# A change to a kernel

A Trainium2 kernel in raw Bass. Each change is traced through the code before it is run; then its result is given, and at the end why.

## The inputs

From the reference program:

~~~python
kernel_name = 'mk_seq_preln_d1_jaxref_r4_d8db09'
~~~

The reference program's inputs, by name, type and shape:

~~~text
L0_attn_x: float32 [8, 1024, 512]
L0_attn_W_to_kv: float32 [128, 512]
L0_attn_W_compress: float32 [64, 128]
L0_attn_ln_gamma: float32 [64]
L0_attn_ln_beta: float32 [64]
L0_attn_W_q_comp: float32 [64, 64]
L0_attn_W_kv_comp: float32 [128, 64]
L0_attn_W_comp2lat: float32 [128, 64]
L0_attn_W_out_res: float32 [512, 128]
L0_attn_b_out_res: float32 [512]
L0_ffn_W1: float32 [2048, 512]
L0_ffn_W2: float32 [512, 2048]
L0_ffn_W3: float32 [2048, 512]
~~~

## The kernel

This version passes the check below. Parts that the changes do not touch are left out, as marked.

~~~python
from collections import namedtuple
from contextlib import ExitStack
import numpy as np
import concourse.bass as bass
from concourse import mybir
F32 = mybir.dt.float32
F32R = mybir.dt.float32r
F16 = mybir.dt.float16
BF16 = mybir.dt.bfloat16
I32 = mybir.dt.int32
ALU = mybir.AluOpType
ACT = mybir.ActivationFunctionType
# ... lines 13 to 15 left out
NH = 16
# ... lines 17 to 22 left out
WFORM = (0, 4, 5, 1, 2, 6, 3)
# ... lines 24 to 37 left out
SUMS_AT = 12
# ... lines 39 to 48 left out
def pt_no(a, t):
    return 32 * (tile_no(a, t) - 8)
def tile_slot(a, t):
    return TILE0 + (6 + 2 * (a % 2)) * t
def end_slot(a):
    return tile_slot(a, 3) + 7
# ... lines 55 to 61 stand in the diff
    return k
def xload_no(s, i):
    return 32 * ((3, 2, 2)[i % 3] * (s - 1) + i // 3 + 1)
def d_no(q, t):
    return 8 * q + t + 1
def norm2_slots(a):
# ... lines 68 to 71 left out
        self.engine, self.known = engine, {}
    def wait_ge(self, sem, value):
        if self.known.get(sem, 0) < value:
            self.engine.wait_ge(sem, value)
            self.known[sem] = value
# ... lines 77 to 79 left out
    def mark(self, instruction):
        instruction.then_inc(self.sem, 1)
        self.n += 1
        return self.n
    def after(self, n):
        self.waits.wait_ge(self.sem, n)
def build_kernel(nc, x, xT, w13, w13t, w2, small, cst, tab, wscr, w2scr, w2tmp, out):
    with ExitStack() as ctx:
# ... lines 88 to 95 left out
        WS = sb("WS", [128, 2, 2, 7, 256], F16)
        XF = sb("XF", [128, 2, 7, 1024], F16)
        XS = sb("XS", [128, 2, 4, 512], F32)
# ... lines 99 to 102 left out
        SH = sb("SH", [128, 2, 512], F32)
# ... lines 104 to 127 left out
        st = sb("st", [128, 208], F32)
        sti = sb("sti", [128, 80], I32)
        afs = sb("afs", [128, 80], F32)
        pbias = sb("pbias", [128, 2], F32)
        XY = ctx.enter_context(nc.psum_tensor("XY", [128, 1024], F32))
        PF = ctx.enter_context(nc.psum_tensor("PF", [128, 4, 512], F32))
        PD = ctx.enter_context(nc.psum_tensor("PD", [128, 2, 512], F32))
        X, Y = XY[:, 0:512], XY[:, 512:1024]
# ... lines 136 to 141 stand in the diff
        flat = ring[:, :, :].rearrange("p a b -> p (a b)")
        R, wsm = flat[:, 4096:6144], flat[:, 6144:8192]
        wf = R[:, 576:832].rearrange("p (i c) -> p i c", i=2)
        wg = R[:, 832:1088].rearrange("p (i c) -> p i c", i=2)
        WcF, WcF2 = (b.rearrange("p (k c) -> p k c", k=4) for b in (R[:, 1600:1856], wsm[:, WCT:WCT + 256]))
# ... lines 147 to 152 left out
        xs = (wsm[:, 0:512], half[:, 6144:7168].bitcast(F32), SH[:, 0, :], hd)
# ... lines 154 to 168 left out
        def col1(a, t, i):
            c = (64, 192)[a] + 4 * t + i
            return st[:, c:c + 1]
# ... lines 172 to 174 left out
        def vt(a):
            return XL2[:, :] if a == 1 else Q[:, :]
        def lat(a, i):
            return banks(a)[1].rearrange("p (t c) -> p t c", t=4)[:, :, 64 * i:64 * i + 64]
        def conv_no(a, k):
# ... lines 180 to 185 stand in the diff
        ones16 = cs[:, ONE16:ONE16 + 1].bitcast(BF16)[:, 0:1]
        idd, msk = cs[:, IDD:IDD + 64], cs[:, MSK:MSK + 128]
        gam, bet = wsm[:, GB:GB + 1], wsm[:, GB + 1:GB + 2]
        def colt(T, i):
            c = 64 + 8 * (T % 2) + i
            return st[:, c:c + 1]
        def xsrc(a, k):
            if a in (1, 3):
                return XS[:, 1, k, :]
# ... lines 195 to 215 left out
        def xquarter(s, half, k):
            if s == 0:
                return XS[:, half, 2 * k:2 * k + 2, :].rearrange("p f (t c) -> p f t c", t=4)
            return XS[:, half, :, k * 256:(k + 1) * 256]
# ... lines 220 to 240 left out
        d_small, d_cst, d_tab, d_had = sem("d_small"), sem("d_cst"), sem("d_tab"), sem("d_had")
# ... lines 242 to 253 left out
        p_fm, p_wb, p_g2 = sem("p_fm"), sem("p_wb"), sem("p_g2")
        p_gu, p_d = sem("p_gu"), sem("p_d")
        a_xh, a_wc, a_wf, a_id, a_cT, a_c0, a_wph = (sem(f"a_{s}") for s in ("xh", "wc", "wf", "id", "cT", "c0", "wph"))
        a_nm, a_VT, a_kh, a_k2, a_k3, a_qh, a_m = (sem(f"a_{s}") for s in ("nm", "VT", "kh", "k2", "k3", "qh", "m"))
        a_ex, a_ph, a_PT, a_ol, a_xn = sem("a_ex"), sem("a_ph"), sem("a_PT"), sem("a_ol"), sem("a_xn")
        a_fe, a_sq, a_w2, a_sc, a_wh, a_xf = (sem(f"a_{s}") for s in ("fe", "sq", "w2", "sc", "wh", "xf"))
        a_cb, a_p5, a_sb, a_sc2, a_hi = (sem(f"a_{s}") for s in ("cb", "p5", "silB", "silC", "hi"))
        v_step = sem("v_step")
# ... lines 262 to 265 left out
        v_mx, v_pl, v_ri, v_oh, v_o, v_x2, v_xs = (sem(f"v_{s}") for s in ("mx", "pl", "ri", "oh", "o", "x2", "xs"))
        v_sc1, v_g2, v_s2, v_w2, v_wl = (sem(f"v_{s}") for s in ("sc1", "g2", "s2", "w2", "wl"))
        v_t, v_xf = sem("v_t"), sem("v_xf")
# ... lines 269 to 273 left out
        def _(sp):
            w = Waits(sp)
            def load_x(a):
                if tenant(a):
                    w.wait_ge(d_out[home(a, 0) // 4], 64 * tenant(a))
                elif a == 4:
                    w.wait_ge(a_wh, wform_no(NH - 1, 1))
                    w.wait_ge(v_wl, wform_no(NH - 1, 1))
                    w.wait_ge(p_wb, NH)
                elif a >= 2:
# ... lines 284 to 288 left out
            def load_xT(a, k):
# ... lines 290 to 293 left out
                elif a == 3:
                    w.wait_ge(v_xf, xf_no(0, 6))
                elif a == 2 and k < 2:
                    w.wait_ge(p_cp, tile_no(0, 1))
                elif a == 2 and k == 3:
# ... lines 299 to 328 left out
            def store_forms(h):
                w.wait_ge(a_wh, wform_no(h, 1))
                w.wait_ge(v_wl, wform_no(h, 1))
                sp.dma_start(wscr[h], WS[:, h % 2].rearrange("p a b c -> p (a b c)")).then_inc(d_wst[h % 2], 16)
            def load_forms(k):
# ... lines 334 to 336 left out
                w.wait_ge(p_gu, gu_no(k - 2, 6))
                sp.dma_start(WS[:, h % 2].rearrange("p a b c -> p (a b c)"), wscr[h]).then_inc(d_wld[h % 2], 16)
# ... lines 339 to 355 left out
            def load_form(s, i):
                w.wait_ge(p_gu, gu_no(NH * s - 1, i))
# ... lines 358 to 459 left out
        def _(pe):
# ... lines 461 to 527 left out
            def pv(a, t):
# ... lines 529 to 532 left out
                for s in range(ns):
                    for h in range(2):
                        i = pe.matmul(X[:, 0:128], V[:, s, :], PT[:, h, s * 128:(s + 1) * 128],
# ... lines 536 to 538 left out
            def outp(a, t):
# ... lines 540 to 543 left out
                pe.matmul(Y, oh[:, :], Mh[:, :], start=True, stop=False)
                pe.matmul(Y, ol[:, :], Ml[:, :], start=False, stop=True).then_inc(p_op, 1)
# ... lines 546 to 567 left out
            def cproj1(a, k):
# ... lines 569 to 574 left out
                elif k == 0 and a:
# ... lines 576 to 610 left out
                w.wait_ge(v_o, tile_no(a, t))
                w.wait_ge(a_ol, tile_no(a, t))
                w.wait_ge(v_M, 1)
                w.wait_ge(a_m, 4)
                pe.matmul(f.P, f.oh[:, :], Mh[:, :], start=True, stop=False)
                pe.matmul(f.P, f.ol[:, :], Ml[:, :], start=False, stop=True).then_inc(p_op, 1)
# ... lines 617 to 626 stand in the diff
                xfree = yfree = (a_xn, 8)
            def hadamard(i, free=None):
                if free:
                    w.wait_ge(*free)
                elif i >= 2:
                    w.wait_ge(a_fe, i - 1)
                if i in (8, 9):
                    w.wait_ge(a_sc, i - 7)
                w.wait_ge(d_w2[i // 4], 16)
                w.wait_ge(d_cst, 16)
# ... lines 637 to 644 stand in the diff
                w.wait_ge(d_had, 16)
                pe.matmul((G, U)[i % 2], had, W2R[i // 4 % 2][:, i % 4 * 512:(i % 4 + 1) * 512], start=True, stop=True).then_inc(p_fm, 1)
            def scale_rows(h, bank=None, free=None):
                nonlocal yfree
                w.wait_ge(g_dg, 2 * h + 2)
                w.wait_ge(d_cst, 16)
                w.wait_ge(*(free or yfree))
                b = Y if bank is None else bank
                pe.matmul(b[:, 0:256], ones16.broadcast_to([128, 128]), dg[:, :], start=True, stop=True).then_inc(p_wb, 1)
                if bank is None:
# ... lines 655 to 662 stand in the diff
                if k == 1:
                    w.wait_ge(v_xf, xf_no(s, i))
                elif h == 0:
                    w.wait_ge(d_XF[i % 3], xload_no(s, i))
                if i == 0:
                    if s == 0:
                        w.wait_ge(a_wh, wform_no(h, 1))
                        w.wait_ge(v_wl, wform_no(h, 1))
# ... lines 671 to 681 left out
                for j in range(2):
                    wh, wl = (WS[:, k % 2, m, WFORM[i], j * 128:(j + 1) * 128] for m in range(2))
                    th, tl = (XF[:, m, i, :].rearrange("p (t f c) -> p f t c", t=4, f=2)[:, j] for m in range(2))
                    pe.matmul(bank, wh, th, start=i < 2 and j == 0, stop=False, skip_group_check=True)
                    pe.matmul(bank, wh, tl, start=False, stop=False, skip_group_check=True)
                    m = pe.matmul(bank, wl, th, start=False, stop=j == 1, skip_group_check=True)
                m.then_inc(p_gu, 1)
# ... lines 689 to 695 stand in the diff
                    m = pe.matmul(PF[:, bank, :], wl, th, start=False, stop=j == 1, skip_group_check=True)
                return m
            def first_step(j):
                w.wait_ge(a_wh, wform_no(0, 1))
# ... lines 700 to 706 stand in the diff
                    block_product(2, 0, 7, True)
                    m = block_product(2, 1, 5, False)
                else:
                    m = block_product(3, 3, 5, False)
                m.then_inc(p_gu, 1)
            def down(i):
# ... lines 713 to 724 left out
                for j in (2 * half, 2 * half + 1):
                    th, tl = (H[:, q % 2, j, m, t * 128:(t + 1) * 128] for m in range(2))
                    wh, wl = (W2S[:, q % 2, j, m, :] for m in range(2))
                    pe.matmul(PD[:, t % 2, :], th, wh, start=j == 0, stop=False)
                    pe.matmul(PD[:, t % 2, :], th, wl, start=False, stop=False)
                    m = pe.matmul(PD[:, t % 2, :], tl, wh, start=False, stop=j == 3)
# ... lines 731 to 733 left out
            for k in range(4):
                m = pe.matmul(G[:, k * 64:(k + 1) * 64], R[:, k * 128:(k + 1) * 128], R[:, 512:576], start=True, stop=True)
            m.then_inc(p_cm, 1)
            w.wait_ge(v_wf, 6)
            for i in range(2):
                m = pe.matmul(X[:, i:i + 1], wf[0:64, i, :], bet[0:64, :], start=True, stop=True)
# ... lines 740 to 743 left out
            pe.matmul(U[0:64, :], wsm[:, WCL:WCL + 64], R[:, 0:512], start=True, stop=True).then_inc(p_m, 1)
# ... lines 745 to 747 left out
            pe.matmul(G, wsm[0:64, WV:WV + 128], R[0:64, 1088:1600], start=True, stop=True).then_inc(p_m, 1)
            cproj1(0, 3)
            w.wait_ge(a_m, 2)
            pe.matmul(U, bet[0:64, :].broadcast_to([64, 128]), R[0:64, 0:512], start=True, stop=True).then_inc(p_m, 1)
# ... lines 752 to 783 left out
            scale_rows(0, G, (a_fe, 7))
# ... lines 785 to 791 left out
            scale_rows(1, U, (a_fe, 8))
# ... lines 793 to 816 left out
            pv1(1, 3, 1)
            outp1(1, 2)
            w.wait_ge(a_fe, NH)
            xtrans1(0, 0)
            outp1(1, 3)
# ... lines 822 to 827 stand in the diff
            xtrans1(1, 2)
            xtrans1(1, 3)
            for k in range(NK):
                s, h = divmod(k, NH)
# ... lines 832 to 838 stand in the diff
                    f = 7 * h + i
                    if s + 1 < NS:
                        for c, slot in slots(s, f):
                            attention(2 * s + 2 + c, slot)
                    if s == 0 and f in SCALE_AT:
                        scale_rows(SCALE_AT[f])
                    if k == SUMS_AT // 7 and i == SUMS_AT % 7:
# ... lines 846 to 851 left out
        def _(ac):
            w = Waits(ac)
            def conv(a, k):
# ... lines 855 to 857 left out
                ac.activation(xparts(a, k)[0], xsrc(a, k), ACT.Copy).then_inc(a_xh, 1)
            def latent(a):
# ... lines 860 to 862 left out
                if a > 2 and a % 2 == 0:
                    w.wait_ge(p_gu, gu_no(NH * (a // 2 - 1), 6))
                n = 64 if a < PLAIN else 128
                ac.activation(work(a)[2][0:n, :], banks(a)[0][0:n, :], ACT.Copy).then_inc(a_cT, 1)
            def latent2(a):
# ... lines 868 to 870 left out
                ac.activation(work(a)[0].rearrange("p (t c) -> p t c", t=4), lat(a, 0), ACT.Copy).then_inc(a_c0, 1)
            def values(a):
# ... lines 873 to 876 left out
                ac.activation(vt(a), banks(a)[0].bitcast(F16)[:, 0:512], ACT.Copy, scale=1.0 / 256).then_inc(a_VT, 1)
            def rope_k(a):
# ... lines 879 to 884 left out
                ac.activation(h, p[0:64, 0:512], ACT.Copy).then_inc(a_kh, 1)
                w.wait_ge(a_kh, one(a))
                ac.activation(Kh[64:128, pos:pos + 512], h.bitcast(F32), ACT.Copy).then_inc(a_k2, 1)
            def keys_low(a):
                pos = a % 2 * 512
                w.wait_ge(v_K, one(a))
                ac.activation(Kl[0:64, pos:pos + 512], Kl[64:128, pos:pos + 512].bitcast(F32), ACT.Copy).then_inc(a_k3, 1)
            def rope_q(a):
# ... lines 893 to 896 left out
                ac.activation(Q[64:128, :], p[64:128, 0:512], ACT.Copy).then_inc(a_qh, 1)
            def exps(a, t):
# ... lines 899 to 902 left out
                ac.activation(PB[:, 0:width], XY[:, 0:width], ACT.Exp, bias=colt(T - 1, 0), scale=0.125,
# ... lines 904 to 906 left out
                for s, e in cuts(width):
                    ac.activation(Ph[:, s:e], PB[:, s:e], ACT.Copy, scale=4096.0).then_inc(a_ph, 1)
            def parts_o(a, t, h, l):
                w.wait_ge(v_oh, tile_no(a, t))
                ac.activation(l[0:64, :], h[0:64, :].bitcast(F32), ACT.Copy).then_inc(a_ol, 1)
# ... lines 912 to 931 left out
            def norms(h, i):
                w.wait_ge(d_n[h % 7], 16 * (h // 7 + 1))
                c = 96 + i * 16 + h
                r = norm_row(h)[:, i * 512:(i + 1) * 512]
                ac.activation(r, r, ACT.Square, accum_out=st[:, c:c + 1]).then_inc(a_nm, 1)
            def exps1(a, t):
# ... lines 938 to 942 left out
                ac.activation(f.E[:, 0:width], f.S[:, 0:width], ACT.Exp, bias=col1(a, t, 0), scale=0.125,
                              accum_out=col1(a, t, 1)).then_inc(a_ex, 1)
            def trans1(a, t, g):
# ... lines 946 to 949 left out
                ac.activation(f.PT[g][:, 0:k], f.T[:, 0:k], ACT.Copy).then_inc(a_PT, 1)
            def parts_o1(a, t):
                f = own(a, t)
                w.wait_ge(v_oh, tile_no(a, t))
                ac.activation(f.ol[0:64, :], f.oh[0:64, :].bitcast(F32), ACT.Copy).then_inc(a_ol, 1)
# ... lines 955 to 961 stand in the diff
                if q:
                    w.wait_ge(a_sq, q)
                ac.activation(junk[:, 0:2048], W2R[q], ACT.Square, accum_out=afs[:, 66 + q:67 + q]).then_inc(a_sq, 1)
            def hadamard(i):
                w.wait_ge(p_fm, i + 1)
                w.wait_ge(a_sq, i // 4 + 1)
                ac.activation(W2R[i // 4][:, i % 4 * 512:(i % 4 + 1) * 512], (G, U)[i % 2], ACT.Copy).then_inc(a_fe, 1)
            def split2(i):
                j = SJ[i]
                w.wait_ge(p_fm, NH + i + 1)
                w.wait_ge(v_s2, 1)
                if i >= 8:
                    w.wait_ge(d_w2st[j // 4 % 2], 16)
                ac.activation(W2S[:, j // 4 % 2, j % 4, 0, :], (G, U)[i % 2], ACT.Copy, scale=afs[:, 32 + j:33 + j]).then_inc(a_w2, 1)
            def scale_rows(h):
                w.wait_ge(p_wb, h + 1)
                w.wait_ge(g_wm, 2 * h)
# ... lines 979 to 990 stand in the diff
                f = slice(0, 4) if part == 0 else slice(4, 7)
                ac.activation(WS[:, h % 2, 0, f, :], WF[:, f, :], ACT.Copy).then_inc(a_wh, 1)
            def tokens_high(s, i):
                rows = v_xs if s else a_xn
                if i in (0, 3):
                    w.wait_ge(rows, tile_no(2 * s, 3))
# ... lines 997 to 1003 stand in the diff
                        w.wait_ge(p_gu, gu_no(0, 5))
                elif i >= 3:
                    w.wait_ge(d_XF[i % 3], xload_no(s, i - 3))
                elif i == 0:
                    w.wait_ge(d_PT, pt_no(2 * s + 1, 3))
                elif i == 1:
                    w.wait_ge(p_pv, group_no(2 * s + 1, 3, 1))
                else:
                    w.wait_ge(*taken(2 * s + 1))
                ac.activation(xpart(s, i, 0), xblock(s, i), ACT.Copy).then_inc(a_xf, 1)
            def copy_b(k):
                w.wait_ge(p_gu, gu_no(k, 0))
                w.wait_ge(v_hA, k)
                ac.activation(PF[:, 1 - k % 2, :], PF[:, k % 2, :], ACT.Copy).then_inc(a_cb, 1)
            def copy_p5(k):
                w.wait_ge(p_gu, gu_no(k, 1))
                if k > 1:
# ... lines 1021 to 1027 stand in the diff
                else:
                    w.wait_ge(p_xt, 8)
                ac.activation(SH[:, i, :], PF[:, (1 - k % 2, 2)[i], :], ACT.Silu, scale=afs[:, k % NH:k % NH + 1]).then_inc((a_sb, a_sc2)[i], 1)
            def high(k):
                q = k // 4
                w.wait_ge(v_hA, k + 1)
# ... lines 1034 to 1038 left out
                ac.activation(H[:, q % 2, k % 4, 0, :], SH[:, :, :].rearrange("p i c -> p (i c)"), ACT.Copy).then_inc(a_hi, 1)
            w.wait_ge(p_cm, 1)
            ac.activation(WcF, G[:, 0:256].rearrange("p (k c) -> p k c", k=4), ACT.Copy).then_inc(a_wf, 1)
            w.wait_ge(d_cst, 16)
            ac.activation(id16[:, :], idn, ACT.Copy).then_inc(a_id, 1)
            w.wait_ge(v_wg, 1)
            ac.activation(Wph[:, :, :], wg, ACT.Copy).then_inc(a_wph, 1)
            w.wait_ge(a_wf, 1)
            ac.activation(Wc[:, :, 0:64], WcF, ACT.Copy).then_inc(a_wc, 1)
            w.wait_ge(p_m, 1)
            ac.activation(R[0:64, 1088:1600], U[0:64, :], ACT.Copy).then_inc(a_m, 1)
            w.wait_ge(p_m, 2)
            ac.activation(R[:, 0:512], G, ACT.Copy).then_inc(a_m, 1)
            w.wait_ge(v_wf, 6)
            ac.activation(WcF2, WcF, ACT.Copy).then_inc(a_wf, 1)
# ... lines 1054 to 1056 left out
            square2(0)
# ... lines 1058 to 1060 left out
            square2(1)
# ... lines 1062 to 1065 left out
            norms(0, 0)
            norms(0, 1)
            norms(1, 0)
            keys_low(0)
            hadamard(3)
            norms(1, 1)
            norms(2, 0)
            norms(2, 1)
            norms(3, 0)
            norms(3, 1)
# ... lines 1076 to 1089 left out
            ac.activation(Mh[:, :], R[:, 576:1088], ACT.Copy).then_inc(a_m, 1)
            ac.activation(Ml[64:128, :], R[64:128, 576:1088], ACT.Copy).then_inc(a_m, 1)
# ... lines 1092 to 1099 left out
            norms(4, 0)
            parts_o1(0, 3)
            norms(4, 1)
            trans1(1, 0, 0)
            square2(2)
            hadamard(8)
            trans1(1, 0, 1)
            scale_rows(1)
            norms(5, 0)
# ... lines 1109 to 1120 stand in the diff
            hadamard(11)
            norms(7, 1)
            trans1(1, 1, 0)
            norms(8, 0)
            hadamard(12)
            norms(8, 1)
# ... lines 1127 to 1132 stand in the diff
            hadamard(14)
            trans1(1, 2, 1)
            parts_o1(1, 1)
# ... lines 1136 to 1160 stand in the diff
            tokens_high(0, 5)
            silu(0, 0)
            tokens_high(0, 1)
            def fill(k, j):
                s, h = divmod(k, NH)
# ... lines 1166 to 1175 left out
                if s + 1 < NS:
                    if f == 96:
                        tokens_high(s + 1, 0)
                    if f == 103:
                        tokens_high(s + 1, 1)
                    if f == 105:
                        tokens_high(s + 1, 2)
                    if f == 108:
                        tokens_high(s + 1, 3)
                    if f == 109:
                        tokens_high(s + 1, 4)
                    if f == 111:
                        tokens_high(s + 1, 5)
                if s and f == 1:
                    tokens_high(s, 6)
            for k in range(NK):
                s, h = divmod(k, NH)
                split = s == 0 and h < NH - 1
                if k and k % 4 == 0:
                    fill(k - 1, 6)
# ... lines 1196 to 1227 stand in the diff
            high(NK - 1)
        @block.vector
        def _(ve):
            w = Waits(ve)
            sv = Steps(w, v_step)
# ... lines 1233 to 1257 left out
            def conv(a, k):
# ... lines 1259 to 1261 left out
                ve.tensor_tensor(l, xsrc(a, k), h.bitcast(F32), ALU.subtract).then_inc(v_xl, 1)
            def xstats(a, ts):
                for t in ts:
                    w.wait_ge(d_x[home(a, t)], 16 * (tenant(a) + 1))
                    ve.bn_stats(st[:, 8 + 6 * t:14 + 6 * t], xrow(a, t)).then_inc(v_bn, 1)
                for t in ts:
                    w.wait_ge(v_bn, tile_no(a, t))
                    k = sv.mark(ve.bn_aggr(st[:, 32 + 2 * t:34 + 2 * t], st[:, 8 + 6 * t:14 + 6 * t]))
# ... lines 1270 to 1274 left out
            def squares(a):
# ... lines 1276 to 1279 left out
                return sv.mark(ve.tensor_reduce(st[:, 40:44], c1b.rearrange("p (t c) -> p t c", t=4), AX.X, ALU.add))
            def norm1(a):
                var = st[:, 32:40].rearrange("p (t c) -> p t c", t=4)[:, :, 1]
                sv.after(kept["stats"])
                k = sv.mark(ve.tensor_scalar(st[:, 44:48], var, EPS / 65536, EPS * EPS / 65536, ALU.mult, ALU.add))
                sv.after(kept["squares"])
                sv.after(k)
                k = sv.mark(ve.scalar_tensor_tensor(st[:, 48:52], st[:, 40:44], 2.0 ** -22, st[:, 44:48], ALU.mult, ALU.add))
                kept["norm1"] = guess(st[:, 48:52], st[:, 52:56], k)
            def norm1_root(a):
                kept["norm1"] = newton(st[:, 48:52], st[:, 52:56], st[:, 56:60], 3, kept["norm1"])
            def norm1_parts(a):
# ... lines 1292 to 1297 left out
                k = sv.mark(ve.tensor_tensor(cn, c3, st[:, 52:56].unsqueeze(2).broadcast_to([128, 4, 64]), ALU.mult))
# ... lines 1299 to 1304 left out
                ve.tensor_tensor(vl, cn, vh, ALU.subtract).then_inc(v_V, 1)
# ... lines 1306 to 1325 left out
            def rope_low(a, i):
# ... lines 1327 to 1330 left out
                if i:
                    w.wait_ge(a_kh, one(a))
                    ve.tensor_tensor(Kl[64:128, pos:pos + 512], p, Kh[0:64, pos:pos + 512].bitcast(F32), ALU.subtract).then_inc(v_K, 1)
                else:
                    w.wait_ge(a_qh, one(a))
                    ve.tensor_tensor(Q[0:64, :], p, Q[64:128, :].bitcast(F32), ALU.subtract).then_inc(v_Q, 1)
            def maxima(a, t):
# ... lines 1338 to 1344 left out
                k = sv.mark(ve.tensor_reduce(colt(T - 1, 1), XY[:, 0:ns * 128], AX.X, ALU.max))
# ... lines 1346 to 1349 left out
            def low(a, t):
                T, width = tile_no(a, t), (4 * (a % 2) + t + 1) * 128
                for g, (s, e) in enumerate(cuts(width)):
                    w.wait_ge(a_ph, part_no(a, t, g))
                    w.wait_ge(*parts_taken(a, t))
                    ve.scalar_tensor_tensor(Pl[:, s:e], PB[:, s:e], 4096.0, Ph[:, s:e], ALU.mult, ALU.subtract).then_inc(v_pl, 1)
# ... lines 1356 to 1361 left out
            def parts_o(a, t, b, h, l):
# ... lines 1363 to 1365 left out
                ve.tensor_tensor(l[64:128, :], b[0:64, :], h[0:64, :].bitcast(F32), ALU.subtract).then_inc(v_o, 1)
            def outp(a, t):
# ... lines 1368 to 1371 left out
                ve.scalar_tensor_tensor(xt, Y, colt(T - 1, 2), xt, ALU.mult, ALU.add).then_inc(v_x2, 1)
                w.wait_ge(v_x2, T)
                kept["x2"] = sv.mark(ve.bn_stats(st[:, 160 + 6 * t:166 + 6 * t], xt))
            def norm2(a):
# ... lines 1376 to 1378 left out
                for t in range(4):
                    k = sv.mark(ve.bn_aggr(st[:, 184 + 2 * t:186 + 2 * t], st[:, 160 + 6 * t:166 + 6 * t]))
                sv.after(k)
                var = st[:, 184:192].rearrange("p (t c) -> p t c", t=4)[:, :, 1]
                k = sv.mark(ve.tensor_scalar(st[:, 80:84], var, EPS, 2.0 ** -18, ALU.add, ALU.mult))
                kept["norm2"] = guess(st[:, 80:84], st[:, 84:88], k)
            def norm2_root(a):
                kept["norm2"] = newton(st[:, 80:84], st[:, 84:88], st[:, 88:92], 3, kept["norm2"])
            def xnorm(a, t):
                sv.after(kept["norm2"])
                w.wait_ge(v_xf, xf_no(a // 2 - 1, 6))
                ve.tensor_scalar(XS[:, a % 2, t, :], xrow(a, t), st[:, 184 + 2 * t:185 + 2 * t], st[:, 84 + t:85 + t],
                                 ALU.subtract, ALU.mult).then_inc(v_xs, 1)
            kept = {}
            def attention(a, slot):
# ... lines 1394 to 1418 left out
                for t in range(4):
# ... lines 1420 to 1426 left out
                    if at == 4 + groups(a):
                        parts_o(a, t, X[:, 0:128], oh, ol)
# ... lines 1429 to 1434 left out
            def max1(a, t):
                f, W = own(a, t), (4 * a + t + 1) * 128
                d = f.S[:, W - 128:W]
                w.wait_ge(p_sc, tile_no(a, t))
                k = sv.mark(ve.tensor_tensor(d, d, msk, ALU.add))
                sv.after(k)
                k = sv.mark(ve.tensor_reduce(col1(a, t, 1), f.S[:, 0:W], AX.X, ALU.max))
                sv.after(k)
                ve.tensor_scalar(col1(a, t, 0), col1(a, t, 1), -0.125, None, ALU.mult).then_inc(v_mx, 1)
# ... lines 1444 to 1448 left out
            def parts_o1(a, t):
# ... lines 1450 to 1455 left out
                ve.tensor_tensor(f.ol[64:128, :], f.O[0:64, :], f.oh[0:64, :].bitcast(F32), ALU.subtract).then_inc(v_o, 1)
            def outp1(a, t):
# ... lines 1458 to 1463 left out
                kept["x2"] = sv.mark(ve.bn_stats(st[:, 160 + 6 * t:166 + 6 * t], xt))
            def xnorm1(a, t):
# ... lines 1466 to 1469 left out
                elif t == 3:
                    w.wait_ge(p_tr, group_no(0, 3, 0))
                ve.tensor_scalar(xs[t], xrow(a, t), st[:, 184 + 2 * t:185 + 2 * t], st[:, 84 + t:85 + t],
                                 ALU.subtract, ALU.mult).then_inc(v_xs, 1)
            def scales(h0, h1):
                n2, e2, f2 = (b.rearrange("p (i h) -> p i h", i=2)[:, :, h0:h1] for b in (st[:, 96:128], sti[:, 16:48], st[:, 128:160]))
# ... lines 1476 to 1490 left out
            def sums():
                f = afs[:, 48:64]
                w.wait_ge(a_sq, 4)
                ve.tensor_reduce(st[:, 3:4], afs[:, 66:70], AX.X, ALU.add).then_inc(v_g2, 1)
                sv.after(kept["factors"])
                k = sv.mark(ve.tensor_tensor(f, afs[:, 32:48], afs[:, 32:48], ALU.mult))
                sv.after(k)
                ve.tensor_reduce(st[:, 2:3], f, AX.X, ALU.max).then_inc(v_g2, 1)
# ... lines 1499 to 1505 stand in the diff
                k = half_exponent(e, st[:, 5:6], k)
                sv.after(k)
                k1 = sv.mark(power(afs[:, 64:65], e, -1.0, 205.0))
                k = sv.mark(power(afs[:, 65:66], e, 1.0, 49.0))
                sv.after(k1)
                ve.tensor_scalar(afs[:, 32:48], afs[:, 32:48], afs[:, 64:65], None, ALU.mult).then_inc(v_s2, 1)
                kept["scale2"] = k
            def split2(i):
                j = SJ[i]
                w.wait_ge(a_w2, i + 1)
                w.wait_ge(v_s2, 1)
                sv.after(kept["scale2"])
                ve.scalar_tensor_tensor(W2S[:, j // 4 % 2, j % 4, 1, :], (G, U)[i % 2], afs[:, 32 + j:33 + j], W2S[:, j // 4 % 2, j % 4, 0, :],
# ... lines 1519 to 1527 stand in the diff
                w.wait_ge(a_xf, xf_no(s, i))
                if s == 0:
                    w.wait_ge(a_nm, norms_in(1, XPART[i]))
# ... lines 1531 to 1537 stand in the diff
                ve.tensor_tensor(xblock(s, i), u, v, ALU.subtract).then_inc(v_t, 1)
            def sum_c(k):
                w.wait_ge(p_gu, gu_no(k, 2))
                w.wait_ge(a_p5, sevens(k))
                w.wait_ge(a_sc2, k)
                ve.tensor_tensor(PF[:, 2, :], PF[:, k % 2, :], p5[:, :], ALU.add).then_inc(v_c, 1)
            def sum_e(k):
                w.wait_ge(p_gu, gu_no(k, 4))
                ve.tensor_tensor(PF[:, 3, :], PF[:, k % 2, :], p5[:, :], ALU.add).then_inc(v_e, 1)
            def hidden(k, i):
                if i:
                    w.wait_ge(a_sc2, k + 1)
                    if k:
                        w.wait_ge(v_e, sevens(k))
                    else:
                        w.wait_ge(p_gu, gu_no(k, 6))
                else:
                    w.wait_ge(a_sb, k + 1)
                    w.wait_ge(p_gu, gu_no(k, 6 if k else 3))
                h = k % NH
                ve.scalar_tensor_tensor(SH[:, i, :], PF[:, (k % 2, 3)[i], :], afs[:, 16 + h:17 + h], SH[:, i, :], ALU.mult,
                                        ALU.mult).then_inc((v_hA, v_hE)[i], 1)
            def low_part(k):
# ... lines 1561 to 1564 left out
                ve.tensor_tensor(H[:, q % 2, k % 4, 1, :], SH[:, :, :].rearrange("p i c -> p (i c)"), H[:, q % 2, k % 4, 0, :],
                                 ALU.subtract).then_inc(v_lo, 1)
# ... lines 1567 to 1575 left out
            m1, m2 = st[:, 0:1], st[:, 1:2]
            ve.memset(VF[:, :, 64:128], 0.0)
            w.wait_ge(d_small, 16)
            k1 = sv.mark(ve.tensor_reduce(m1, wsm[:, WTK:WTK + 512], AX.X, ALU.add))
            k2 = sv.mark(ve.tensor_reduce(m2, wsm[:, WCT:WCT + 64], AX.X, ALU.add))
# ... lines 1581 to 1585 left out
            ve.tensor_scalar(R[:, 0:512], wsm[:, WTK:WTK + 512], m1, None, ALU.subtract).then_inc(v_cc, 1)
            sv.after(k2)
            ve.tensor_scalar(R[:, 512:576], wsm[:, WCT:WCT + 64], m2, None, ALU.subtract).then_inc(v_cc, 1)
# ... lines 1589 to 1599 left out
            ve.tensor_tensor(Wpl[:, :, :], wg, Wph[:, :, :].bitcast(F32), ALU.subtract).then_inc(v_wp, 1)
            w.wait_ge(p_pb, 1)
            ve.tensor_copy(pbias[:, :], X[:, 0:2]).then_inc(v_pb, 1)
            w.wait_ge(a_wc, 1)
            ve.tensor_tensor(Wc[:, :, 64:128], WcF, Wc[:, :, 0:64].bitcast(F32), ALU.subtract).then_inc(v_wc, 1)
# ... lines 1605 to 1608 left out
            ve.tensor_tensor(bb[:, :], U, wsm[:, BIAS:BIAS + 512], ALU.add).then_inc(v_bb, 1)
# ... lines 1610 to 1624 left out
            max1(0, 0)
            max1(0, 1)
            max1(0, 2)
            max1(0, 3)
# ... lines 1629 to 1641 left out
            ve.tensor_tensor(Ml[0:64, :], R[0:64, 576:1088], Mh[0:64, :].bitcast(F32), ALU.subtract).then_inc(v_M, 1)
            parts_o1(0, 0)
            max1(1, 0)
            parts_o1(0, 1)
            outp1(0, 0)
            parts_o1(0, 2)
            inverse1(1, 0)
            parts_o1(0, 3)
            outp1(0, 1)
            outp1(0, 2)
# ... lines 1652 to 1665 stand in the diff
            inverse1(1, 2)
            xnorm1(0, 2)
            inverse1(1, 3)
            parts_o1(1, 1)
            factors(0, 4)
            xnorm1(0, 3)
            outp1(1, 1)
            parts_o1(1, 2)
            parts_o1(1, 3)
# ... lines 1675 to 1700 stand in the diff
                if s + 1 < NS:
                    for c, slot in slots(s, f):
                        attention(2 * s + 2 + c, slot)
                if s == 0:
                    if f == SUMS_AT - 2:
# ... lines 1706 to 1710 left out
                if s + 1 < NS:
                    if f == 97:
                        tokens_low(s + 1, 0)
                    if f == 102:
                        tokens_sum(s + 1, 1)
                    if f == 103:
                        tokens_sum(s + 1, 4)
                    if f == 104:
                        tokens_low(s + 1, 1)
                        tokens_sum(s + 1, 2)
                    if f == 106:
                        tokens_low(s + 1, 2)
                    if f == 109:
                        tokens_low(s + 1, 3)
                    if f == 110:
                        tokens_low(s + 1, 4)
                        tokens_sum(s + 1, 6)
                if s:
                    if f == 0:
                        tokens_low(s, 5)
                    if f == 2:
# ... lines 1732 to 1743 stand in the diff
                    low_part(k - 1)
                fill(k, 1)
                if k:
                    sum_c(k)
                    out_rows((k - 1) // 4 - 1, 2 * ((k - 1) % 4) + 1)
                fill(k, 2)
                if k and s == 0 and h < NH - 1:
                    forms_low(h + 1, 0)
# ... lines 1752 to 1754 left out
                if k == 1:
                    tokens_low(0, 6)
                if k and s == 0 and h < NH - 1:
                    forms_low(h + 1, 1)
                fill(k, 4)
                hidden(k, 1)
# ... lines 1761 to 1764 left out
            hidden(NK - 1, 0)
# ... lines 1766 to 1770 left out
        def _(gp):
# ... lines 1772 to 1777 left out
            def diagonals(h):
# ... lines 1779 to 1781 left out
                for i in range(2):
                    c = 128 + i * 16 + h
                    gp.tensor_scalar(dg[:, i * 128:(i + 1) * 128], idn, st[:, c:c + 1], None, ALU.mult).then_inc(g_dg, 1)
            def forms(h):
                w.wait_ge(a_sc, h + 1)
                w.wait_ge(d_raw, 16 * (h + 1))
                if h:
                    w.wait_ge(a_wh, wform_no(h - 1, 1))
                    w.wait_ge(v_wl, wform_no(h - 1, 1))
                for i in range(2):
                    u, v = (b[:, 2 * i:2 * i + 2, :].rearrange("p f (k c) -> p (f k) c", k=2) for b in (RAW, WF))
                    f = sc[:, i * 128:(i + 1) * 128].unsqueeze(1).broadcast_to([128, 4, 128])
                    gp.tensor_tensor(v, u, f, ALU.mult).then_inc(g_wm, 1)
                w.wait_ge(g_wm, 2 * h + 2)
                gp.tensor_tensor(WF[:, 4, :], WF[:, 2, :], WF[:, 3, :], ALU.add).then_inc(g_s, 1)
                w.wait_ge(g_s, 4 * h + 1)
                if h == 0:
                    w.wait_ge(a_wh, 1)
                    w.wait_ge(v_wl, 1)
                gp.tensor_tensor(WF[:, 2, :], WF[:, 0, :], WF[:, 2, :], ALU.subtract).then_inc(g_s, 1)
                gp.tensor_tensor(WF[:, 5, :], WF[:, 4, :], WF[:, 0, :], ALU.subtract).then_inc(g_s, 1)
                w.wait_ge(g_s, 4 * h + 3)
                gp.tensor_tensor(WF[:, 6, :], WF[:, 1, :], WF[:, 5, :], ALU.subtract).then_inc(g_s, 1)
# ... lines 1805 to 1829 left out
def constants():
# ... lines 1831 to 1837 left out
    cst = np.concatenate([had, np.eye(128), two, mask, np.ones((128, 1)), one16, had16], 1).astype(np.float32)
# ... lines 1839 to 1842 left out
def kernel(L0_attn_x, L0_attn_W_to_kv, L0_attn_W_compress, L0_attn_ln_gamma, L0_attn_ln_beta, L0_attn_W_q_comp,
# ... lines 1844 to 1858 left out
    small = np.concatenate([
        a(L0_attn_W_to_kv), a(L0_attn_W_compress).T, twice(a(L0_attn_W_q_comp).T), twice(kv[0:64].T),
        twice(np.concatenate([wv, wv], 1)), a(L0_attn_W_comp2lat), a(L0_attn_W_out_res).T,
        col(L0_attn_ln_gamma), col(L0_attn_ln_beta), np.broadcast_to(a(L0_attn_b_out_res)[None, :], (128, 512))], 1)
# ... lines 1863 to 1874 left out
~~~

## The check

Each version is built for the chip and then run in the instruction-level simulator with its race detector on. The run must end, and the outputs must be finite and agree with the reference within bounds. A version can fail by a data race, a semaphore race, a deadlock, NaN or inf, wrong values, a read of memory that it has not written, or a refusal by the build. The simulator fills memory that was never written with NaN and refuses most reads of bytes that still belong to an earlier tile. The race detector takes semaphore waits and drains, with what follows from them, as order. Queue order serves between TensorE's matmuls and transposes, except in the row-tile case below; on another engine it does not order a compute instruction's write after an earlier compute instruction's read, whatever the distance. It also counts as data races, when nothing orders them, two engines on one PSUM bank and 32-partition quadrant, reads included; two matmuls from different row tiles of one tiling mode into one bank and quadrant; and two Pool instructions in which different Q7 cores both read or both write the same 16 partitions, the cores being counted from each operand's start partition. A wait on an engine's compute instruction covers its earlier compute instructions. Most reads of SBUF or PSUM bytes last written under another tensor's name are refused, padding included.

## Change 1, to the kernel above

~~~diff
--- before.py
+++ after.py
@@ -55,7 +55,9 @@
 def gu_no(k, i):
     return 7 * k + i + 1
 def xf_no(s, i):
-    return 7 * s + i + 2 if s else (0, 4, 6, 1, 5, 3, 7, 2)[i] + 1
+    return 7 * s + i + 2 if s else (0, 4, 5, 1, 6, 3, 7, 2)[i] + 1
+def t_no(s, i):
+    return 4 * s + ({1: 1, 4: 2, 2: 3, 6: 4} if s else {1: 1, 2: 2, 4: 3, 6: 4})[i]
 def wform_no(h, part):
     return 2 * h + part + 2
 def sevens(k):
@@ -136,6 +138,7 @@
         X16, Y16 = X.bitcast(F16), Y.bitcast(F16)
         WF = WX[:, 0:1792].rearrange("p (f c) -> p f c", f=7)
         dg = WX[:, 1792:1920].bitcast(BF16)
+        a21 = (WS[:, 1, 1, 5, :], WS[:, 1, 1, 6, :])
         G, U = PD[:, 0, :], PD[:, 1, :]
         rows = XF[:, :, :, :].rearrange("p a b c -> p (a b c)").bitcast(F32).rearrange("p (h c) -> p h c", h=7)
         junk = WS[:, 1].rearrange("p b c d -> p (b c d)").bitcast(BF16)
@@ -180,6 +183,8 @@
             return tile_no(a, k) - 4 * PLAIN
         def latent_ready(a):
             return (a_c0, one(a)) if a < PLAIN else (v_c0, one(a) - PLAIN)
+        def xbank(a, t):
+            return (X, Y, G, U)[t] if a else (G, U)[t % 2]
         def banks(a):
             return (PF[:, 0, :], PF[:, 1, :]) if a == 0 else (X, Y)
         had, idn, ones = cs[:, HAD:HAD + 128], cs[:, IDN:IDN + 128], cs[:, ONE:ONE + 1]
@@ -617,10 +622,10 @@
             def xtrans1(a, t):
                 nonlocal xfree, yfree
                 n = tile_no(a, t)
-                b, f = ((G, U), (X, Y))[a][t % 2], xs[t]
+                b, f = xbank(a, t), xs[t]
                 w.wait_ge(v_xs, n)
                 if t >= 2:
-                    w.wait_ge(a_xn, n - 2)
+                    w.wait_ge(a_xn, n - 4 if a else n - 2)
                 for j in range(4):
                     i = pe.transpose(b[:, j * 128:(j + 1) * 128], f[:, j * 128:(j + 1) * 128], idn)
                 i.then_inc(p_xt, 1)
@@ -637,8 +642,9 @@
                 pe.matmul((G, U)[i % 2], had, W2R[i // 4][:, i % 4 * 512:(i % 4 + 1) * 512], start=True, stop=True).then_inc(p_fm, 1)
             def hadamard2(i):
                 if i < 2:
-                    w.wait_ge(v_s2, 1)
-                    w.wait_ge(a_xn, 4)
+                    w.wait_ge(a_xn, 7 + i)
+                    if i == 1:
+                        w.wait_ge(v_s2, 1)
                 else:
                     w.wait_ge(v_w2, i - 1)
                 w.wait_ge(d_w2v[i // 4 % 2], 16 * (i // 8 + 1))
@@ -655,8 +661,8 @@
                     yfree = (a_sc, h + 1)
             def sums():
                 w.wait_ge(v_g2, 2)
-                w.wait_ge(a_xn, 3)
-                pe.matmul(G[:, 0:2], ones.broadcast_to([128, 128]), st[:, 2:4], start=True, stop=True).then_inc(p_g2, 1)
+                w.wait_ge(a_xn, 8)
+                pe.matmul(U[:, 0:2], ones.broadcast_to([128, 128]), st[:, 2:4], start=True, stop=True).then_inc(p_g2, 1)
             def product(k, i):
                 s, h = divmod(k, NH)
                 bank = PF[:, (k % 2, 3, k % 2, 1 - k % 2, k % 2, 2, k % 2)[i], :]
@@ -689,7 +695,7 @@
             def block_product(bank, f, i, first):
                 w.wait_ge(v_xf, xf_no(0, i))
                 for j in range(2):
-                    wh, wl = (WS[:, f == 2, m, (0, 1, 6, 3)[f], j * 128:(j + 1) * 128] for m in range(2))
+                    wh, wl = (b[:, j * 128:(j + 1) * 128] for b in (a21 if f == 2 else (WS[:, 0, m, f, :] for m in range(2))))
                     th, tl = (XF[:, m, XPART[i], :].rearrange("p (t f c) -> p f t c", t=4, f=2)[:, j] for m in range(2))
                     pe.matmul(PF[:, bank, :], wh, th, start=first and j == 0, stop=False, skip_group_check=True)
                     pe.matmul(PF[:, bank, :], wh, tl, start=False, stop=False, skip_group_check=True)
@@ -700,7 +706,7 @@
                 w.wait_ge(v_wl, wform_no(0, 1))
                 w.wait_ge(v_x2, 8)
                 if j < 4:
-                    m = block_product((1, 1, 0, 0)[j], j, (0, 3)[j % 2], j % 2 == 0)
+                    m = block_product((1, 0)[j % 2], (0, 2, 1, 3)[j], (0, 3)[j // 2], j < 2)
                 elif j == 4:
                     m = block_product(3, 2, 7, True)
                 elif j == 5:
@@ -822,6 +828,8 @@
             xtrans1(0, 1)
             xtrans1(0, 2)
             xtrans1(0, 3)
+            first_step(0)
+            first_step(1)
             w.wait_ge(v_x2, 8)
             xtrans1(1, 0)
             xtrans1(1, 1)
@@ -832,7 +840,7 @@
                 for i in range(7):
                     if k:
                         product(k, i)
-                    else:
+                    elif i > 1:
                         first_step(i)
                     if i in (1, 3, 5, 6):
                         down(4 * k + (1, 3, 5, 6).index(i) - 1)
@@ -955,7 +963,7 @@
             def xtrans1(a, t):
                 w.wait_ge(p_xt, tile_no(a, t))
                 w.wait_ge(p_cp, 8)
-                ac.activation(XS[:, a, :, t * 128:(t + 1) * 128], ((G, U), (X, Y))[a][t % 2].rearrange("p (j c) -> p j c", j=4),
+                ac.activation(XS[:, a, :, t * 128:(t + 1) * 128], xbank(a, t).rearrange("p (j c) -> p j c", j=4),
                               ACT.Copy).then_inc(a_xn, 1)
             def square2(q):
                 w.wait_ge(d_w2[q], 16)
@@ -979,12 +987,11 @@
                 ac.activation(sc[:, :], (G, U, Y)[min(h, 2)][:, 0:256], ACT.Copy).then_inc(a_sc, 1)
             def a21_high():
                 w.wait_ge(g_wm, 2)
-                w.wait_ge(a_sq, 4)
-                ac.activation(WS[:, 1, 0, 6, :], WF[:, 2, :], ACT.Copy).then_inc(a_wh, 1)
+                ac.activation(a21[0], WF[:, 2, :], ACT.Copy).then_inc(a_wh, 1)
             def forms_high(h, part):
                 w.wait_ge(g_s, 4 * h + 4)
-                if h == 1 and part == 1:
-                    w.wait_ge(p_gu, gu_no(0, 4))
+                if h == 1:
+                    w.wait_ge(a_sq, 4)
                 if h >= 2:
                     w.wait_ge(p_gu, gu_no(h - 2, 6))
                     w.wait_ge(d_wst[h % 2], 16 * (h // 2))
@@ -997,7 +1004,7 @@
                 elif i in (5, 7):
                     w.wait_ge(rows, tile_no(2 * s + 1, 3))
                 else:
-                    w.wait_ge(v_t, 4 * s + {1: 1, 4: 2, 2: 3, 6: 4}[i])
+                    w.wait_ge(v_t, t_no(s, i))
                 if s == 0:
                     w.wait_ge(a_nm, norms_in(0, XPART[i]))
                     if i == 6:
@@ -1021,7 +1028,7 @@
                     w.wait_ge(v_e, sevens(k - 1))
                 ac.activation(p5[:, :], PF[:, 3, :], ACT.Copy).then_inc(a_p5, 1)
             def silu(k, i):
-                w.wait_ge(p_gu, gu_no(k, ((3, 5) if k else (1, 5))[i]))
+                w.wait_ge(p_gu, gu_no(k, ((3, 5) if k else (2, 5))[i]))
                 if k:
                     w.wait_ge(a_hi, k)
                     w.wait_ge(v_lo, k)
@@ -1109,12 +1116,12 @@
             norms(5, 1)
             exps1(1, 1)
             parts_o1(1, 0)
+            a21_high()
             hadamard(9)
             hadamard(10)
-            square2(3)
-            a21_high()
             norms(6, 0)
             norms(6, 1)
+            square2(3)
             forms_high(0, 0)
             forms_high(0, 1)
             norms(7, 0)
@@ -1127,6 +1134,7 @@
             exps1(1, 2)
             hadamard(13)
             norms(9, 0)
+            norms(9, 1)
             exps1(1, 3)
             trans1(1, 1, 1)
             trans1(1, 2, 0)
@@ -1136,25 +1144,24 @@
             trans1(1, 3, 0)
             hadamard(15)
             trans1(1, 3, 1)
-            norms(9, 1)
+            norms(10, 0)
             parts_o1(1, 2)
-            norms(10, 0)
+            norms(10, 1)
             parts_o1(1, 3)
-            norms(10, 1)
             xtrans1(0, 0)
-            norms(11, 0)
             xtrans1(0, 1)
-            norms(11, 1)
             xtrans1(0, 2)
             xtrans1(0, 3)
             tokens_high(0, 0)
             tokens_high(0, 3)
+            norms(11, 0)
+            norms(11, 1)
             norms(12, 0)
             norms(12, 1)
+            forms_high(1, 0)
+            forms_high(1, 1)
             xtrans1(1, 0)
-            norms(13, 0)
             xtrans1(1, 1)
-            norms(13, 1)
             xtrans1(1, 2)
             xtrans1(1, 3)
             tokens_high(0, 7)
@@ -1196,32 +1203,36 @@
                 if k:
                     copy_b(k)
                 if k == 1:
-                    norms(14, 1)
+                    tokens_high(0, 4)
+                    norms(13, 1)
                 if k:
                     high(k - 1)
                 if k == 1:
-                    norms(15, 0)
+                    norms(14, 0)
                 fill(k, 0)
                 if k:
                     copy_p5(k)
                 if k == 1:
+                    norms(14, 1)
+                    tokens_high(0, 6)
+                    norms(15, 0)
                     norms(15, 1)
-                    tokens_high(0, 6)
                 fill(k, 1)
-                if split:
+                if split and k > 1:
                     forms_high(h + 1, 0)
                     forms_high(h + 1, 1)
                 fill(k, 2)
                 if k:
                     silu(k, 0)
-                else:
-                    tokens_high(0, 4)
                 fill(k, 3)
+                if k == 1:
+                    forms_high(2, 0)
+                    forms_high(2, 1)
                 fill(k, 4)
                 silu(k, 1)
                 fill(k, 5)
                 if k == 0:
-                    norms(14, 0)
+                    norms(13, 0)
                     tokens_high(0, 2)
                 if k % 4 < 3:
                     fill(k, 6)
@@ -1499,7 +1510,7 @@
             def scale2():
                 e = sti[:, 12:13]
                 w.wait_ge(p_g2, 1)
-                k = sv.mark(ve.tensor_copy(st[:, 4:6], G[:, 0:2]))
+                k = sv.mark(ve.tensor_copy(st[:, 4:6], U[:, 0:2]))
                 sv.after(k)
                 k = sv.mark(ve.scalar_tensor_tensor(st[:, 5:6], st[:, 4:5], float(2 ** 11), st[:, 5:6], ALU.mult, ALU.mult))
                 sv.after(k)
@@ -1519,9 +1530,11 @@
                                         ALU.mult, ALU.subtract).then_inc(v_w2, 1)
             def a21_low():
                 w.wait_ge(a_wh, 1)
-                ve.tensor_tensor(WS[:, 1, 1, 6, :], WF[:, 2, :], WS[:, 1, 0, 6, :], ALU.subtract).then_inc(v_wl, 1)
+                ve.tensor_tensor(a21[1], WF[:, 2, :], a21[0], ALU.subtract).then_inc(v_wl, 1)
             def forms_low(h, part):
                 w.wait_ge(a_wh, wform_no(h, part))
+                if h == 1 and part == 1:
+                    w.wait_ge(p_gu, gu_no(0, 4))
                 f = slice(0, 4) if part == 0 else slice(4, 7)
                 ve.tensor_tensor(WS[:, h % 2, 1, f, :], WF[:, f, :], WS[:, h % 2, 0, f, :], ALU.subtract).then_inc(v_wl, 1)
             def tokens_low(s, i):
@@ -1531,7 +1544,7 @@
                 ve.tensor_tensor(xpart(s, i, 1), xblock(s, i), xpart(s, i, 0), ALU.subtract).then_inc(v_xf, 1)
             def tokens_sum(s, i):
                 w.wait_ge(v_xs if s else a_xn, tile_no(2 * s + 1, 3))
-                w.wait_ge(v_t, 4 * s + {1: 0, 4: 1, 2: 2, 6: 3}[i])
+                w.wait_ge(v_t, t_no(s, i) - 1)
                 w.wait_ge(v_xf, xf_no(s, {1: 0, 4: 0 if s else 7, 2: 1, 6: 3}[i]))
                 b12, b22 = xquarter(s, 1, 0), xquarter(s, 1, 1)
                 u, v = {1: (b12, xblock(s, 0)), 4: (b22, b12), 2: (b22, xblock(s, 1)), 6: (xblock(s, 3), xblock(s, 2))}[i]
@@ -1652,14 +1665,14 @@
             max1(1, 1)
             outp1(0, 3)
             parts_o1(1, 0)
-            a21_low()
             norm2(0)
             inverse1(1, 1)
             norm2_root(0)
+            a21_low()
             outp1(1, 0)
+            max1(1, 2)
             forms_low(0, 0)
             forms_low(0, 1)
-            max1(1, 2)
             xnorm1(0, 0)
             xnorm1(0, 1)
             max1(1, 3)
@@ -1675,26 +1688,22 @@
             outp1(1, 2)
             outp1(1, 3)
             norm2(1)
+            tokens_low(0, 0)
             norm2_root(1)
             xnorm1(1, 0)
             xnorm1(1, 1)
-            tokens_low(0, 0)
             xnorm1(1, 2)
             xnorm1(1, 3)
             tokens_low(0, 3)
+            forms_low(1, 0)
             tokens_low(0, 7)
             tokens_low(0, 5)
             tokens_sum(0, 1)
-            tokens_sum(0, 4)
-            tokens_low(0, 1)
-            forms_low(1, 0)
             forms_low(1, 1)
-            tokens_sum(0, 2)
-            tokens_low(0, 4)
             def fill(k, j):
                 s, h = divmod(k, NH)
                 f = 7 * h + j
-                if s == 0 and f == SUMS_AT + 1:
+                if s == 0 and f == SUMS_AT:
                     scale2()
                 if s == 0 and f in SPLIT_FIRST:
                     split2(SPLIT_AT[f])
@@ -1732,12 +1741,18 @@
                         tokens_low(s, 6)
             for k in range(NK):
                 s, h = divmod(k, NH)
-                if k:
+                if k > 1:
                     hidden(k - 1, 0)
                     if k % 4 == 0 or k == 3:
                         fill(k - 1, 6)
+                if k == 0:
+                    hidden(0, 0)
+                    tokens_low(0, 1)
+                    tokens_sum(0, 2)
                 if k == 1:
+                    tokens_sum(0, 4)
                     tokens_low(0, 2)
+                    tokens_low(0, 4)
                     tokens_sum(0, 6)
                 fill(k, 0)
                 if k:
~~~

### Trace

1. Hunks, in order.
   - `xf_no` for s=0 now orders tokens 0,3,7,5,1,2,4,6, and `t_no` is new.
   - `a21` moves to WS[1,1,5] and WS[1,1,6].
   - `xbank` puts a=1 tiles 2 and 3 in G and U.
   - PE `xtrans1`, `hadamard2` and `sums` change waits. `sums` and `scale2` use U.
   - `block_product` and `first_step` are reordered. Steps 0 and 1 are hoisted above `xtrans1(1,0)`.
   - ACT: `a21_high` drops `a_sq`. `forms_high(1)` waits `a_sq` 4 and is hoisted. `silu(0,0)` waits step 2. The norms, `square2(3)` and token calls move.
   - DVE: `forms_low(1,1)` gains the `gu_no(0,4)` wait. `a21_low`, `max1(1,2)`, `tokens_*`, `hidden(0,0)` and `scale2` move.

2. Do the token counts match issue order? ACT issues `tokens_high(0,·)` as 0,3,7,5,1, then 2 at k=0, then 4 and 6 at k=1. DVE issues the lows 0,3,7,5, then 1 at k=0, 2 and 4 at k=1, and 6 later. `xf_no(0,·)` gives 1,2,3,4,5,6,7,8 in that order. Sums go 1,2,4,6, and `t_no(0,·)` gives 1,2,3,4. For s=1 the sums run 1,4,2,6, which is the s branch. Both tables agree.

3. Does a21 collide with junk? WS[:,1] has 3584 fp16 columns. `square2` writes junk[:,0:2048], while a21 is at 3072..3583. They are disjoint, so dropping `a_sq` there exposes nothing. `forms_high(1)` writes plane 0, columns 0..1791, which overlap junk, and waits `a_sq` 4. `forms_low(1,0)` writes columns 1792..2815, behind `a_wh` 4, which follows that wait. `forms_low(1,1)` writes 2816..3583 over a21 and waits p_gu 5. PE's a21 reads are steps 1 and 4, counts 2 and 5. Closed.

4. Can early `forms_high(1)` block? It waits g_s 8. Pool's printed waits in `forms(1)`, those on its own `g_wm` and `g_s` apart, are `a_sc` 2, `d_raw` 32, `a_wh` 3 and `v_wl` 3. `a_wh` 3 and `v_wl` 3 come from `forms_high(0)` and `forms_low(0)`, both issued earlier. `forms(0)` needs `v_wl` 1 from `a21_low`, which follows `parts_o1(1,0)` and `inverse1(1,1)` on DVE. ACT issues `exps1(1,1)` and `parts_o1(1,0)` before `a21_high`, so no circle forms in the printed lines. `hadamard(12)` needs `a_sq` 4, and `square2(3)` still precedes it.

5. First products. Step 0 is bank 1, form 0, token 0, start. Step 1 is bank 0, a21, token 0, start. Step 2 is bank 1, form 1, token 3. Step 3 is bank 0, form 3, token 3. Bank 1 is complete at p_gu 3, where `silu(0,0)` waits. Bank 0 is complete at 4, where `hidden(0,0)` waits. Each start precedes its accumulation. The Trainium skill's PSUM page says start clears written bits for the bank's quadrants, so separate banks keep the two groups apart. Both hoisted steps wait `v_x2` 8, so the old attention tenants of PF are covered.

6. Transposes. Tile (1,2) writes G and waits `a_xn` 3, the read of tile (0,2) from G. Tile (1,3) writes U and waits `a_xn` 4, the read of (0,3). X and Y are first written after `v_x2` 8. `hadamard2(0)` writes G after `a_xn` 7. `hadamard2(1)` writes U after `a_xn` 8 and `v_s2`, which covers the `scale2` read of U. `sums` writes U after `a_xn` 8. `scale2` at f=12 waits `p_g2`; its PE producer is at k=1, i=5, after `product(1,5)`, and its input `v_g2` comes from f=10. That closes.

7. Does hoisting `hidden(0,0)` hang? It needs `a_sb` 1 and p_gu 4. DVE has already issued lows 0 and 3. Before it, `forms_low(1,1)` needs p_gu 5, so step 4 needs low 7, also issued. `silu(0,0)` needs p_gu 3. `tokens_high(0,1)` needs `v_t` 1, the sum after low 5. `tokens_high(0,2)` needs `v_t` 2, after low 1 and `hidden(0,0)`. `tokens_high(0,4)` waits `v_t` 3 at k=1, and the sum stands at the head of DVE's k=1 trip. Before it, ACT's `copy_b(1)` needs p_gu 8 and `v_hA` 1, both obtainable.

8. Norm rows. `product` reads XF part i for token i, so part 5 is token 5; token 6's wait for p_gu 6 fits token 7 sharing part 6. Lows 7 and 5 wait `norms_in(1, XPART[i])`. ACT now issues only norms up to 12 (a_nm 26) before `tokens_high(0,1)`; 13 comes after `silu(0,1)`. Can those lows need 27 or 28? If so, DVE blocks and ACT waits `v_t` 1 for ever. `norm_row`, `norms_in` and `XPART` are left out. A plain map in which heads 9..15 are the last tenants of all seven rows is ruled out: the earlier order needed at least 12 parts free by a_nm 29, and that map frees 11. So some heads lie elsewhere, but which row head 13 uses cannot be settled.

9. The new order is consistent with a map where only parts needed from low 2 onward depend on head 13: `tokens_low(0,2)` and `tokens_low(0,4)` stand at k=1, where ACT issues `norms(13,1)` without waiting for them. Norms 14 and 15 shift later, beyond `high(0)` or `copy_p5(1)`; their rows are in left-out lines. Their factor consumers are not printed either.

10. `forms_high(2)` moves after `fill(1,3)`. Its `gu_no(0,6)` and `d_wst` waits are satisfied by earlier work. DVE holds `forms_low(2,0)` before its own `fill(1,3)`, so ACT's `fill(1,3)` must not depend on that fill; attention items at f=10 are in left-out lines. `low_part(0)`, which `silu(1,0)` needs, is issued earlier.

11. Weighing: counts, banks and WS overlaps all close. The riskiest new access is `forms_low(1,1)` over a21, closed by `w.wait_ge(p_gu, gu_no(0, 4))`. The remaining exposure is a hang through the delayed head 13 norms, which the printed lines do not establish. The forecast is a pass with moderate confidence.

Verdict before the run: it passes the check (chance of passing: 60 in 100).

### Result

The version passed the check. It also gave the right result on a Trainium2 chip.

## Why change 1 passed

A near version failed with a data race:

~~~text
PsumBankConflict: PSUM bank conflict (core 0): DVE READ(PD) and the earlier PE WRITE(PD) both use PSUM bank 6, partitions 0-31, and nothing orders them: the earlier instruction is PE instruction #305 and engine DVE is only synchronized with PE instructions through #298.
Prior Instruction I-1736 :  PE Matmult wait:S[d_had]>=16 out=[dt.float32@PD_set:[[1024, 128], [1, 512]]] in=[dt.float32@H_set+4096:[[8192, 128], [1, 512]], dt.float32@cst_s_set:[[578, 128], [1, 128]]] start_tensor_calc=True stop_tensor_calc=True tile_size=(128, 128) tile_position=(0, 0)  update:S[p_fm]++1
[cut]
~~~

From that version to this one:

~~~diff
--- before.py
+++ after.py
@@ -1511,5 +1511,5 @@
                 e = sti[:, 12:13]
                 w.wait_ge(p_g2, 1)
-                k = sv.mark(ve.tensor_copy(st[:, 4:6], G[:, 0:2]))
+                k = sv.mark(ve.tensor_copy(st[:, 4:6], U[:, 0:2]))
                 sv.after(k)
                 k = sv.mark(ve.scalar_tensor_tensor(st[:, 5:6], st[:, 4:5], float(2 ** 11), st[:, 5:6], ALU.mult, ALU.mult))
~~~

The easiest place to break is the `scale2` read of the sums. The change lets `hadamard2(0)` write G behind `w.wait_ge(a_xn, 7 + i)` and the weight and constant loads, with no wait on `v_s2`; `w.wait_ge(v_s2, 1)` is now kept for `i == 1`. That is sound only because `sums` and `scale2` both moved to U. `scale2` waits `p_g2` 1 and copies `U[:, 0:2]`. Its last instruction increments `v_s2` after the `sv.after` chain, and only then does `hadamard2(1)` write U.

The near version left the copy on `G[:, 0:2]` and differs in that line alone. XY takes banks 0 and 1, PF 2 to 5, so G is bank 6. The message names a PE write of PD at offset 0, incrementing `p_fm`, against a DVE read of bank 6, with DVE synchronized only through PE #298 while the write is #305. The write is a `hadamard2` product into G, since of the two functions that increment `p_fm` only `hadamard2` waits `d_had`; as `Waits` issues that wait once, it is `hadamard2(0)`. The read is that copy, the one line that differs from the version that passes. #298 is likely the `sums` matmul. The copy would also take columns that `sums` never wrote; the run stopped at the conflict.

The deciding rule is in the message and the Trainium skill's PSUM page: two engines on one bank and quadrant need an order. In the kernel before the change G was safe because `hadamard2(0)` waited `v_s2` 1.

The trace in hindsight. The forecast was right. Step 6 decided it: it put the `sums` write and `scale2` read in U and closed the read with `v_s2` before `hadamard2(1)`. It did not say that G is left free of `v_s2`, and step 11 ranked `forms_low(1,1)` as riskiest instead. Steps 8 and 9 rested on the left-out `norm_row`, `norms_in` and `XPART`; the row maps there, with their 12 and 11 parts, are guesses. Step 10 left the items at f=10 open. The pass settles the feared hangs through head 13 and `fill(1,3)`: neither occurs.

To carry over. When a wait on a reader's semaphore is narrowed to one of two alternating PSUM banks, check that the producer, the reader and the still-guarded writer all name that same bank.
